# A change to a kernel

A Trainium2 kernel in Tile for eight cores. Each change is traced through the code before it is run; then its result is given, and at the end why.

## The inputs

From the reference program:

~~~python
kernel_name = 'mk_prb_d1_jaxref_r8_150ec5'
~~~

The reference program's inputs, by name, type and shape, before any split over the cores:

~~~text
L0_attn_X: bfloat16 [32, 256, 128]
L0_attn_Wq: bfloat16 [128, 128]
L0_attn_Wk: bfloat16 [128, 128]
L0_attn_Wv: bfloat16 [128, 128]
L0_attn_Wo: bfloat16 [128, 128]
L0_attn_We: bfloat16 [16, 128]
L0_ffn_gate_w: bfloat16 [8, 128]
L0_ffn_w1: bfloat16 [512, 8, 128]
L0_ffn_b1: bfloat16 [8, 512]
L0_ffn_w2: bfloat16 [128, 8, 512]
L0_ffn_b2: bfloat16 [8, 128]
~~~

## The kernel

This version passes the check below.

~~~python
import concourse.bass as bass
import concourse.tile as tile
from concourse import mybir
from concourse.libnrt import ArmIdentity
from concourse.kernels.custom_comms.operand import get_peer_info
BF = mybir.dt.bfloat16
F32 = mybir.dt.float32
U32 = mybir.dt.uint32
ALU = mybir.AluOpType
ACT = mybir.ActivationFunctionType
AX = mybir.AxisListType
ENG = mybir.EngineType
NB, S, D, H, DK, DE = 4, 256, 128, 16, 8, 16
NT = NB * S // 128
E, F = 8, 512
SCALE = 1.0 / (DK ** 0.5)
HT = NT // 2
CAP = 192
NSC = CAP * E // 128
EW = 2 * F
FAR = 1 << 20
PASSES = 3
DEN = (1e-25, 1e30)
NG = 16
PRE = 10
def input_shard_spec():
    ax = ("core_a", "core_b", "hbm")
    return {"L0_attn_X": (ax, None, None), "L0_ffn_w1": (None, ax, None),
            "L0_ffn_w2": (None, ax, None), "L0_ffn_b1": (ax, None)}
def kernel(tc, ins, outs):
    nc = tc.nc
    out = outs[0]
    X = ins["L0_attn_X"]
    phys = {ArmIdentity(i, n=128).logical: ArmIdentity(i, n=128).pa for i in range(128)}
    with (
        tc.sbuf_pool(name="const", bufs=1) as cp,
        tc.sbuf_pool(name="work", bufs=3) as wp,
        tc.sbuf_pool(name="probs", bufs=6) as pp,
        tc.tile_pool(name="dram", bufs=1, space=bass.MemoryType.DRAM) as dp,
        tc.psum_pool(name="ps_s", bufs=3) as ps_s,
        tc.psum_pool(name="ps_m", bufs=1) as ps_m,
    ):
        wall = cp.tile([128, E, EW], BF, name="wall")
        every = cp.tile([128, 8, NB, 2 * D], BF, name="every")
        av_bank = ps_m.tile([128, 2, H, DK + 1], F32, name="av_bank")
        misc = ps_m.tile([128, 512], F32, name="misc")
        def scratch(dt=F32):
            return misc[:] if dt == F32 else misc[:].bitcast(BF)
        def pair_of_banks():
            t = ps_s.tile([128, 2, 512], F32, name="hd", tag="sp")
            return t[:, 0, :], t[:, 1, :]
        with tc.collective(replica_groups=[list(range(8))], shared_outs=[wall[:], every[:]], sems=3) as cc:
          with tc.manual_schedule(engines={ENG.Activation, ENG.PE}):
            x_sb = cp.tile([128, NT, D], BF, name="x_sb")
            Xv = X[:, :, :].rearrange("b (p t) d -> p b (t d)", t=2)
            xb = x_sb[:].rearrange("p (b t) d -> p b (t d)", t=2)
            wnat = cp.tile([128, 4, D], BF, name="wnat")
            wegn = cp.tile([24, D], BF, name="wegn")
            w1n = cp.tile([128, 4, D], BF, name="w1n")
            w2n = cp.tile([128, F], BF, name="w2n")
            mine = cp.tile([128, EW], BF, name="mine")
            b2n = cp.tile([E, D], BF, name="b2n")
            nc.sync.dma_start(out=xb[:, 0:2, :], in_=Xv[:, 0:2, :])
            nc.scalar.dma_start(out=wnat[:, 1, :], in_=ins["L0_attn_Wk"][:, :])
            nc.sync.dma_start(out=wnat[:, 0, :], in_=ins["L0_attn_Wq"][:, :])
            nc.scalar.dma_start(out=wegn[0:16, :], in_=ins["L0_attn_We"][:, :])
            nc.sync.dma_start(out=xb[:, 2:4, :], in_=Xv[:, 2:4, :])
            nc.sync.dma_start(out=wegn[16:24, :], in_=ins["L0_ffn_gate_w"][:, :])
            nc.sync.dma_start(out=w1n[:], in_=ins["L0_ffn_w1"][:, :, :].rearrange("(c p) e d -> p (c e) d", p=128))
            nc.sync.dma_start(out=w2n[:], in_=ins["L0_ffn_w2"][:, :, :].rearrange("d e f -> d (e f)"))
            nc.sync.dma_start(out=mine[127:128, 0:F], in_=ins["L0_ffn_b1"][:, :])
            nc.sync.dma_start(out=wnat[:, 2, :], in_=ins["L0_attn_Wv"][:, :])
            nc.sync.dma_start(out=wnat[:, 3, :], in_=ins["L0_attn_Wo"][:, :])
            nc.sync.dma_start(out=b2n[:], in_=ins["L0_ffn_b2"][:, :])
            epsb = cp.tile([128, 1], F32, name="epsb")
            nc.vector.memset(epsb[:], 1e-5)
            warm = cp.tile([128, 1], F32, name="warm")
            nc.scalar.activation(out=warm[:], in_=epsb[:], func=ACT.Sqrt)
            aq = cp.tile([128, H, 32], BF, name="aq")
            ak = cp.tile([128, H, 32], BF, name="ak")
            nc.vector.memset(aq[:], 0.0)
            nc.vector.memset(ak[:], 0.0)
            zt = cp.tile([128, NSC * D], BF, name="zt")
            nc.vector.memset(zt[:], 0.0)
            G = cp.tile([128, 2, NT, D], BF, name="G")
            nc.vector.memset(G[:], 0.0)
            Xs = [dp.tile([128 * NSC, D], BF, name=f"Xs{h}") for h in range(2)]
            Ys = [dp.tile([128 * NSC, D], BF, name=f"Ys{h}") for h in range(2)]
            for h in range(2):
                nc.sync.dma_start(out=Xs[h][:, :].rearrange("(p s) d -> p (s d)", p=128), in_=zt[:])
            ident = cp.tile([128, 128], BF, name="ident")
            nc.gpsimd.memset(ident[:], 1.0)
            nc.gpsimd.affine_select(out=ident[:], in_=ident[:], pattern=[[-1, 128]], compare_op=ALU.is_equal,
                                    fill=0.0, base=0, channel_multiplier=1)
            ones = cp.tile([128, 128], BF, name="ones")
            nc.gpsimd.memset(ones[:], 1.0)
            iota8 = cp.tile([128, E], F32, name="iota8")
            nc.gpsimd.iota(iota8[:], pattern=[[1, E]], base=0, channel_multiplier=0, allow_small_or_imprecise_dtypes=True)
            su = cp.tile([128, 128], BF, name="su")
            nc.gpsimd.affine_select(out=su[:], in_=ones[:], pattern=[[1, 128]], compare_op=ALU.is_gt,
                                    fill=0.0, base=0, channel_multiplier=-1)
            ce = cp.tile([128, 2, E], F32, name="ce")
            ce4 = ce[:].rearrange("p r (i j) -> p r i j", j=2)
            nc.gpsimd.iota(ce4[:, 0, :, :], pattern=[[3, E // 2], [1, 2]], base=0, channel_multiplier=0, allow_small_or_imprecise_dtypes=True)
            nc.gpsimd.iota(ce4[:, 1, :, :], pattern=[[0, E // 2], [64 * NSC - 1, 2]], base=2 - 128 * NSC, channel_multiplier=0,
                           allow_small_or_imprecise_dtypes=True)
            vaug = cp.tile([128, NT, H, DK + 1], BF, name="vaug")
            nc.gpsimd.memset(vaug[:, :, :, DK:DK + 1], 1.0)
            gT = cp.tile([128, E], BF, name="gT")
            wvT = cp.tile([128, D], BF, name="wvT")
            woT = cp.tile([128, D], BF, name="woT")
            hd = [pair_of_banks() for _ in range(3)]
            tw = scratch(BF)
            nc.tensor.transpose(tw[:, 0:128], wnat[:, 1, :], ident[:])
            nc.tensor.transpose(tw[:, 256:280], wegn[:], ident[0:24, 0:24])
            nc.tensor.transpose(tw[:, 128:256], wnat[:, 0, :], ident[:])
            web = tw[:, 256:256 + DE].unsqueeze(1).to_broadcast([128, H, DE])
            st = cp.tile([128, NT, 6], F32, name="st")
            mv = cp.tile([128, NT, 2], F32, name="mv")
            rstd = cp.tile([128, NT], F32, name="rstd")
            xn = cp.tile([128, NT, D], BF, name="xn")
            xnT = cp.tile([128, NT, 128], BF, name="xnT")
            def emit_st(t0, t1):
                for t in range(t0, t1):
                    nc.vector.bn_stats(out=st[:, t, :], in_=x_sb[:, t, :])
            def emit_ag(t0, t1):
                for t in range(t0, t1):
                    nc.vector.bn_aggr(out=mv[:, t, :], in_=st[:, t, :])
                sl = slice(t0, t1)
                nc.scalar.activation(out=rstd[:, sl], in_=mv[:, sl, 1], func=ACT.Sqrt, bias=epsb[:])
            def emit_norm(t0, t1):
                sl = slice(t0, t1)
                nc.vector.reciprocal(out=rstd[:, sl], in_=rstd[:, sl])
                for t in range(t0, t1):
                    nc.vector.tensor_scalar(out=xn[:, t, :], in0=x_sb[:, t, :], scalar1=mv[:, t, 0:1],
                                            scalar2=rstd[:, t:t + 1], op0=ALU.subtract, op1=ALU.mult)
            def emit_xt(t0, t1, bank):
                tp = bank.bitcast(BF)
                for t in range(t0, t1):
                    nc.tensor.transpose(tp[:, (t - t0) * 128:(t - t0) * 128 + 128], xn[:, t, :], ident[:])
                return lambda: nc.vector.tensor_copy(out=xnT[:, t0:t1, :].rearrange("p t q -> p (t q)"), in_=tp[:, 0:128 * (t1 - t0)])
            qk = cp.tile([128, NG, 2, S], BF, name="qk")
            def emit_qk(n, kbank=None, act=False):
                b, g = divmod(n, 4)
                rhs = xnT[:, 2 * b:2 * b + 2, :].rearrange("p t q -> p (t q)")
                qp = scratch().rearrange("p (i q) -> p i q", i=2)
                kp = qp[:, 0, :] if kbank is None else kbank[:, 0:S]
                for o, w in ((kp, ak), (qp[:, 1, :], aq)):
                    nc.tensor.matmul(o, lhsT=w[:, 4 * g:4 * g + 4, :].rearrange("p h r -> p (h r)"), rhs=rhs, start=True, stop=True)
                if act:
                    return lambda: nc.scalar.copy(out=qk[:, n, :, :], in_=qp)
                if kbank is None:
                    nc.vector.tensor_copy(out=qk[:, n, :, :], in_=qp)
                else:
                    nc.scalar.copy(out=qk[:, n, 0, :], in_=kp)
                    nc.vector.tensor_copy(out=qk[:, n, 1, :], in_=qp[:, 1, :])
            pts = {}
            def emit_s(n):
                sps = [ps_s.tile([128, 2, 2, S], F32, name="sp") for _ in range(2)]
                for kt in range(2):
                    for j in range(4):
                        nc.tensor.matmul(sps[j // 2][:, j % 2, kt, :], lhsT=qk[32 * j:32 * j + 32, n, 0, kt * 128:kt * 128 + 128],
                                         rhs=qk[32 * j:32 * j + 32, n, 1, :], start=True, stop=True)
                for jp in range(2):
                    pt = pp.tile([128, 2, 2, S], BF, name="pt")
                    pts[2 * n + jp] = (pt, sps[jp])
            def emit_exp(u):
                pt, sp = pts[u]
                nc.scalar.activation(out=pt[:], in_=sp[:], func=ACT.Exp, scale=SCALE)
            rc = cp.tile([128, NB, 2, H], F32, name="rc")
            on = cp.tile([128, NB, 2, H, DK], BF, name="on")
            def emit_av(u):
                n, jp = divmod(u, 2)
                b, g = divmod(n, 4)
                pt, _ = pts.pop(u)
                for jj in range(2):
                    h = 4 * g + jp * 2 + jj
                    for qt in range(2):
                        for kt in range(2):
                            nc.tensor.matmul(av_bank[:, qt, h, :], lhsT=pt[:, jj, kt, qt * 128:qt * 128 + 128],
                                             rhs=vaug[:, 2 * b + kt, h, :], start=(kt == 0), stop=(kt == 1))
                if u % 8 == 7:
                    emit_on(b)
            def emit_on(b):
                nc.vector.reciprocal(out=rc[:, b, :, :], in_=av_bank[:, :, :, DK])
                nc.vector.tensor_tensor(out=on[:, b, :, :, :], in0=av_bank[:, :, :, 0:DK],
                                        in1=rc[:, b, :, :].unsqueeze(3).to_broadcast([128, 2, H, DK]), op=ALU.mult)
            acc = cp.tile([128, NT, D], F32, name="acc")
            ot = cp.tile([128, NB, 2 * 128], BF, name="ot")
            def emit_fin1(b):
                ps = scratch(BF)
                for qt in range(2):
                    nc.tensor.transpose(ps[:, qt * 128:qt * 128 + 128], on[:, b, qt, :, :].rearrange("p h r -> p (h r)"), ident[:])
                nc.vector.tensor_copy(out=ot[:, b, :], in_=ps[:, 0:256])
            def emit_fin2(b):
                fin = scratch()[:, 0:256].rearrange("p (t d) -> p t d", d=D)
                for qt in range(2):
                    nc.tensor.matmul(fin[:, qt, :], lhsT=ot[:, b, qt * 128:qt * 128 + 128], rhs=woT[:], start=True, stop=False)
                    nc.tensor.matmul(fin[:, qt, :], lhsT=gateT[:, 2 * b + qt, :], rhs=b2n[:], start=False, stop=True)
                nc.vector.tensor_tensor(out=acc[:, 2 * b:2 * b + 2, :], in0=fin, in1=x_sb[:, 2 * b:2 * b + 2, :], op=ALU.add)
            def emit_v(hf):
                vp = scratch().rearrange("p (t h r) -> p t h r", t=4, h=H)
                for i in range(4):
                    nc.tensor.matmul(vp[:, i, :, :], lhsT=xnT[:, 4 * hf + i, :], rhs=wvT[:], start=True, stop=True)
                nc.vector.tensor_copy(out=vaug[:, 4 * hf:4 * hf + 4, :, 0:DK], in_=vp)
            head = tc.manual_schedule(engines={ENG.DVE})
            head.__enter__()
            emit_st(0, 2)
            emit_ag(0, 2)
            emit_st(2, 4)
            emit_norm(0, 2)
            nc.scalar.copy(out=ak[:, :, 0:DK], in_=tw[:, 0:128].rearrange("p (h r) -> p h r", h=H))
            nc.scalar.copy(out=ak[:, :, DK:DK + DE], in_=web)
            nc.scalar.copy(out=aq[:, :, 0:DK], in_=tw[:, 128:256].rearrange("p (h r) -> p h r", h=H))
            nc.scalar.mul(out=aq[:, :, DK:DK + DE], in_=web, mul=0.1 / SCALE)
            nc.scalar.copy(out=gT[:], in_=tw[:, 256 + DE:256 + DE + E])
            ev = emit_xt(0, 2, hd[0][0])
            emit_st(4, 6)
            ev()
            emit_st(6, 8)
            emit_ag(2, 8)
            emit_qk(0, hd[1][0])
            nc.scalar.activation(out=warm[:], in_=epsb[:], func=ACT.Exp)
            emit_s(0)
            emit_norm(2, 8)
            ev = emit_qk(1, act=True)
            emit_xt(2, 4, hd[2][0])()
            emit_xt(4, 8, hd[2][1])()
            emit_exp(0)
            ev()
            emit_exp(1)
            av_flat = av_bank[:].rearrange("p q h r -> p (q h r)")
            lg_ps = av_flat[:, 0:NT * E].rearrange("p (t e) -> p t e", e=E)
            for t in range(NT):
                nc.tensor.matmul(lg_ps[:, t, :], lhsT=xnT[:, t, :], rhs=gT[:], start=True, stop=True)
            lg = cp.tile([128, NT, E], F32, name="lg")
            nc.vector.tensor_copy(out=lg[:], in_=lg_ps)
            w1d = cp.tile([128, 4, D], BF, name="w1d")
            nc.gpsimd.tensor_tensor(out=w1d[:], in0=w1n[:], in1=w1n[:, :, D - 1:D].to_broadcast([128, 4, D]), op=ALU.subtract)
            def emit_expert_weights():
                t1 = scratch(BF)
                for c in range(4):
                    nc.tensor.transpose(t1[:, c * 128:c * 128 + 128], w1d[:, c, :], ident[:])
                for c in range(4):
                    nc.tensor.transpose(t1[:, F + c * 128:F + c * 128 + 128], w2n[:, c * 128:c * 128 + 128], ident[:])
                nc.vector.tensor_copy(out=mine[0:127, 0:F], in_=t1[0:127, 0:F])
                nc.vector.tensor_copy(out=mine[:, F:EW], in_=t1[:, F:EW])
                cc.remote_dma_broadcast_einops(wall[:], mine[:], remote_sem=cc.sems[0], repeat="R p f -> S p R f")
                cc.wait_inc(cc.sems[0], 16, acquire=[wall[:]])
            def emit_wvo():
                tv = av_flat[:, 64:192].bitcast(BF)
                nc.tensor.transpose(tv[:, 0:128], wnat[:, 2, :], ident[:])
                nc.tensor.transpose(tv[:, 128:256], wnat[:, 3, :], ident[:])
                def ev():
                    nc.vector.tensor_copy(out=wvT[:], in_=tv[:, 0:128])
                    nc.vector.tensor_copy(out=woT[:], in_=tv[:, 128:256])
                return ev
            emit_s(1)
            ev_wvo = emit_wvo()
            ev = emit_qk(2, act=True)
            emit_exp(2)
            ev()
            mx = cp.tile([128, NT, 8], F32, name="mx")
            mi = cp.tile([128, NT, 8], U32, name="mi")
            for t in range(NT):
                nc.vector.max(out=mx[:, t, :], in_=lg[:, t, :])
            for t in range(NT):
                nc.vector.max_index(out=mi[:, t, :], in_max=mx[:, t, :], in_values=lg[:, t, :])
            ev_wvo()
            mif = cp.tile([128, 2, NT], F32, name="mif")
            nc.vector.tensor_copy(out=mif[:].rearrange("p k t -> p t k"), in_=mi[:, :, 0:2])
            oh = cp.tile([128, 2, NT, E], BF, name="oh")
            nc.vector.tensor_tensor(out=oh[:].rearrange("p k t e -> p (k t) e"),
                                    in0=iota8[:].unsqueeze(1).to_broadcast([128, 2 * NT, E]),
                                    in1=mif[:].rearrange("p k t -> p (k t)").unsqueeze(2).to_broadcast([128, 2 * NT, E]), op=ALU.is_equal)
            ms = cp.tile([128, 2, HT, E], BF, name="ms")
            nc.vector.tensor_tensor(out=ms[:].rearrange("p h t e -> p (h t) e"), in0=oh[:, 0, :, :], in1=oh[:, 1, :, :], op=ALU.add)
            emit_v(0)
            ex = cp.tile([128, NT, E], F32, name="ex")
            nc.vector.tensor_tensor(out=ex[:], in0=mx[:], in1=mx[:, :, 0:1].to_broadcast([128, NT, E]), op=ALU.subtract)
            idx = cp.tile([128, 2, NT], U32, name="idx")
            xs = [cp.tile([128, NSC, D], BF, name=f"xs{h}") for h in range(2)]
            rk, q, q1, q2 = (cp.tile([128, NT, E], F32, name=f"rows{i}") for i in range(4))
            qm = cp.tile([128, 2, NT, E], F32, name="qm")
            def emit_rows(r, q, ix):
                bc = [128, NT, E]
                nc.vector.scalar_tensor_tensor(out=q[:], in0=r[:], scalar=float(NSC), in1=ce[:, 0:1, :].to_broadcast(bc), op0=ALU.mult, op1=ALU.add)
                nc.vector.scalar_tensor_tensor(out=q1[:], in0=r[:], scalar=128.0, in1=ce[:, 1:2, :].to_broadcast(bc), op0=ALU.is_ge, op1=ALU.mult)
                nc.vector.tensor_scalar(out=q2[:], in0=r[:], scalar1=float(CAP), scalar2=float(FAR), op0=ALU.is_ge, op1=ALU.mult)
                nc.vector.tensor_tensor(out=q[:], in0=q[:], in1=q1[:], op=ALU.add)
                nc.vector.tensor_tensor(out=q[:], in0=q[:], in1=q2[:], op=ALU.add)
                for k in range(2):
                    nc.vector.tensor_tensor(out=qm[:, k, :, :], in0=oh[:, k, :, :], in1=q[:], op=ALU.mult)
                with nc.allow_low_precision("slot rows are integers, exact in every format used"):
                    nc.vector.tensor_reduce(out=ix[:], in_=qm[:], axis=AX.X, op=ALU.add)
            def emit_scatter(h, ix, dst, xt):
                scs = []
                for t in range(h * HT, h * HT + HT):
                    for k in range(2):
                        i = nc.gpsimd.indirect_dma_start(out=dst[:, :], out_offset=bass.IndirectOffsetOnAxis(ap=ix[:, k, t:t + 1], axis=0),
                                                         in_=xn[:, t, :], in_offset=None, oob_is_err=False)
                        for p in scs:
                            tc.declare_no_dep(i.ins, p.ins, reason="slots of different assignments are different rows")
                        scs.append(i)
                nc.sync.dma_start(out=xt[:].rearrange("p s d -> p (s d)"), in_=dst[:, :].rearrange("(p s) d -> p (s d)", p=128))
            def emit_route():
                pf = av_flat[:, 0:NT * E].rearrange("p (h t e) -> p h t e", h=2, e=E)
                nc.tensor.matmul(pf, lhsT=su[:], rhs=ms[:], start=True, stop=False)
                for tt in range(HT - 1):
                    n = HT - 1 - tt
                    nc.tensor.matmul(pf[:, :, tt + 1:HT, :], lhsT=ones[:], rhs=ms[:, :, tt:tt + 1, :].to_broadcast([128, 2, n, E]),
                                     start=False, stop=(tt == HT - 2))
                nc.vector.tensor_copy(out=rk[:], in_=pf.rearrange("p h t e -> p (h t) e"))
                emit_rows(rk, q, idx)
                nc.vector.memset(xn[:, :, D - 1:D], 1.0)
                for h in range(2):
                    emit_scatter(h, idx, Xs[h], xs[h])
            pr = cp.tile([128, 2, NT], F32, name="pr")
            gateb = cp.tile([128, NT, E], BF, name="gateb")
            gateT = cp.tile([E, NT, 128], BF, name="gateT")
            def emit_probs():
                nc.scalar.activation(out=ex[:], in_=ex[:], func=ACT.Exp)
                sm = cp.tile([128, NT], F32, name="sm")
                nc.vector.tensor_reduce(out=sm[:], in_=ex[:], axis=AX.X, op=ALU.add)
                nc.vector.reciprocal(out=sm[:], in_=sm[:])
                nc.vector.tensor_tensor(out=pr[:], in0=ex[:, :, 0:2].rearrange("p t k -> p k t"),
                                        in1=sm[:].unsqueeze(1).to_broadcast([128, 2, NT]), op=ALU.mult)
                gm = cp.tile([128, 2, NT, E], F32, name="gm")
                nc.vector.tensor_tensor(out=gm[:].rearrange("p k t e -> p (k t) e"), in0=oh[:].rearrange("p k t e -> p (k t) e"),
                                        in1=pr[:].rearrange("p k t -> p (k t)").unsqueeze(2).to_broadcast([128, 2 * NT, E]), op=ALU.mult)
                nc.vector.tensor_tensor(out=gateb[:], in0=gm[:, 0, :, :], in1=gm[:, 1, :, :], op=ALU.add)
            def emit_gatet():
                gt = scratch(BF)
                for t in range(NT):
                    nc.tensor.transpose(gt[0:E, t * 128:t * 128 + 128], gateb[:, t, :], ident[:])
                nc.vector.tensor_copy(out=gateT[:].rearrange("p t q -> p (t q)"), in_=gt[0:E, :])
            xeT = [cp.tile([128, E, CAP], BF, name=f"xeT{h}") for h in range(2)]
            ys = [cp.tile([128, NSC, D], BF, name=f"ys{h}") for h in range(2)]
            def emit_xet(x, xe, banks):
                for i in range(2):
                    xp = banks[i].bitcast(BF).rearrange("p (j q) -> p j q", q=128)
                    for j in range(6):
                        nc.tensor.transpose(xp[:, j, :], x[:, 6 * i + j, :], ident[:])
                    x3 = xp[:, 0:6, :].rearrange("p (i j) q -> p i j q", j=3)
                    xev = xe[:, 4 * i:4 * i + 4, :]
                    nc.vector.tensor_copy(out=xev[:, :, 0:128].rearrange("p (i j) q -> p i j q", j=2), in_=x3[:, :, 0:2, :])
                    nc.vector.tensor_copy(out=xev[:, :, 128:CAP].rearrange("p (i j) q -> p i j q", j=2),
                                          in_=x3[:, :, 2, :].rearrange("p i (j q) -> p i j q", j=2))
            hTs = {}
            def emit_h(xe, e):
                hp = ps_s.tile([128, 4, 256], F32, name="hp", tag="sp")
                for c in range(4):
                    nc.tensor.matmul(hp[:, c, 0:CAP], lhsT=wall[:, e, c * 128:c * 128 + 128], rhs=xe[:, e, :], start=True, stop=True)
                hT = wp.tile([128, 4, CAP], BF, name="hT", bufs=5)
                nc.scalar.activation(out=hT[:], in_=hp[:, :, 0:CAP], func=ACT.Gelu_apprx_tanh)
                hTs[e] = hT
            def emit_y(y, i):
                yp = scratch().rearrange("p (s d) -> p s d", d=D)
                hs = [hTs.pop(2 * i + j) for j in range(2)]
                for j in range(2):
                    for c in range(4):
                        nc.tensor.matmul(yp[:, j, :], lhsT=hs[j][:, c, 0:128], rhs=wall[:, 2 * i + j, F + c * 128:F + c * 128 + 128],
                                         start=(c == 0), stop=(c == 3))
                for c in range(4):
                    for j in range(2):
                        nc.tensor.matmul(yp[64 * j:64 * j + 64, 2, :], lhsT=hs[j][:, c, 128:CAP],
                                         rhs=wall[:, 2 * i + j, F + c * 128:F + c * 128 + 128], start=(c == 0), stop=(c == 3))
                nc.vector.tensor_copy(out=y[:, 3 * i:3 * i + 3, :], in_=yp[:, 0:3, :])
            def emit_experts(x, xe, y):
                emit_xet(x, xe, pair_of_banks())
                emit_h(xe, 0)
                emit_h(xe, 1)
                for i in range(E // 2):
                    if i < E // 2 - 1:
                        emit_h(xe, 2 * i + 2)
                        emit_h(xe, 2 * i + 3)
                    emit_y(y, i)
            def emit_gather(h, ix, y, src, g):
                nc.sync.dma_start(out=src[:, :].rearrange("(p s) d -> p (s d)", p=128), in_=y[:].rearrange("p s d -> p (s d)"))
                for t in range(h * HT, h * HT + HT):
                    for k in range(2):
                        nc.gpsimd.indirect_dma_start(out=g[:, k, t, :], out_offset=None, in_=src[:, :],
                                                     in_offset=bass.IndirectOffsetOnAxis(ap=ix[:, k, t:t + 1], axis=0), oob_is_err=False)
            ysum = cp.tile([128, NT, D], F32, name="ysum")
            def emit_ysum(h, g, o, add=None):
                for t in range(h * HT, h * HT + HT):
                    if add is None:
                        nc.vector.tensor_scalar(out=o[:, t, :], in0=g[:, 0, t, :], scalar1=pr[:, 0, t:t + 1], scalar2=None, op0=ALU.mult)
                    for k in range(0 if add else 1, 2):
                        nc.vector.scalar_tensor_tensor(out=o[:, t, :], in0=g[:, k, t, :], scalar=pr[:, k, t:t + 1], in1=o[:, t, :],
                                                       op0=ALU.mult, op1=ALU.add)
            early = {4: emit_gatet, 6: lambda: emit_fin2(0), 10: lambda: emit_fin2(1), 14: lambda: emit_fin2(2)}
            late = {0: emit_expert_weights, 3: lambda: emit_v(1), 5: lambda: emit_fin1(0),
                    11: lambda: emit_ysum(0, G, ysum), 13: lambda: emit_fin1(2)}
            held = []
            emit_route()
            head.__exit__(None, None, None)
            NOK = NB * 2 * H + 2 * NT
            def emit_guard():
                ok = cp.tile([128, NOK], F32, name="ok")
                cnt = cp.tile([128, 1], F32, name="cnt")
                cntb = cp.tile([128, 1], BF, name="cntb")
                flag = cp.tile([1, 1], mybir.dt.int32, name="flag")
                na = NB * 2 * H
                rcf = rc[:].rearrange("p b t h -> p (b t h)")
                nc.vector.tensor_scalar(out=ok[:, 0:na], in0=rcf, scalar1=1.0 / DEN[1], scalar2=None, op0=ALU.is_ge)
                nc.vector.scalar_tensor_tensor(out=ok[:, 0:na], in0=rcf, scalar=1.0 / DEN[0], in1=ok[:, 0:na], op0=ALU.is_le, op1=ALU.mult)
                nc.vector.tensor_scalar(out=ok[:, na:NOK], in0=idx[:].rearrange("p k t -> p (k t)"), scalar1=float(FAR), scalar2=None, op0=ALU.is_lt)
                nc.vector.tensor_reduce(out=cnt[:], in_=ok[:], axis=AX.X, op=ALU.add)
                nc.vector.tensor_copy(out=cntb[:], in_=cnt[:])
                fp = scratch()
                nc.tensor.matmul(fp[0:1, 0:1], lhsT=cntb[:], rhs=ones[:, 0:1], start=True, stop=True)
                nc.vector.tensor_copy(out=flag[:], in_=fp[0:1, 0:1])
                bad = nc.values_load(flag[0:1, 0:1], min_val=0, max_val=128 * NOK)
                with tc.If(bad < 128 * NOK):
                    emit_general()
            def emit_general():
                for n in range(NG):
                    b, g = divmod(n, 4)
                    for qt in range(2):
                        sp = ps_s.tile([128, 4, S], F32, name="sg", tag="sp")
                        for j in range(4):
                            nc.tensor.matmul(sp[:, j, :], lhsT=qk[32 * j:32 * j + 32, n, 1, qt * 128:qt * 128 + 128],
                                             rhs=qk[32 * j:32 * j + 32, n, 0, :], start=True, stop=True)
                        top = wp.tile([128, 4], F32, name="top")
                        nc.vector.tensor_reduce(out=top[:], in_=sp[:], axis=AX.X, op=ALU.max)
                        nc.vector.tensor_scalar(out=top[:], in0=top[:], scalar1=-SCALE, scalar2=None, op0=ALU.mult)
                        pg = wp.tile([128, 4, S], BF, name="pg")
                        for j in range(4):
                            nc.scalar.activation(out=pg[:, j, :], in_=sp[:, j, :], func=ACT.Exp, scale=SCALE, bias=top[:, j:j + 1])
                        tp = scratch(BF).rearrange("p (j k q) -> p j k q", j=4, k=2)
                        for j in range(4):
                            for kt in range(2):
                                nc.tensor.transpose(tp[:, j, kt, :], pg[:, j, kt * 128:kt * 128 + 128], ident[:])
                        pgt = wp.tile([128, 4, 2, 128], BF, name="pgt")
                        nc.vector.tensor_copy(out=pgt[:], in_=tp)
                        for j in range(4):
                            for kt in range(2):
                                nc.tensor.matmul(av_bank[:, qt, 4 * g + j, :], lhsT=pgt[:, j, kt, :], rhs=vaug[:, 2 * b + kt, 4 * g + j, :],
                                                 start=(kt == 0), stop=(kt == 1))
                    if g == 3:
                        emit_on(b)
                        emit_fin1(b)
                        emit_fin2(b)
                rkp = cp.tile([128, NT, E], F32, name="rkp")
                neg = cp.tile([128, NT, E], F32, name="neg")
                ixp = cp.tile([128, 2, NT], U32, name="ixp")
                Xg = dp.tile([128 * NSC, D], BF, name="Xg")
                Yg = dp.tile([128 * NSC, D], BF, name="Yg")
                for p in range(1, PASSES):
                    nc.vector.tensor_scalar(out=rkp[:], in0=rk[:], scalar1=float(-p * CAP), scalar2=None, op0=ALU.add)
                    nc.vector.tensor_scalar(out=neg[:], in0=rkp[:], scalar1=0.0, scalar2=float(FAR), op0=ALU.is_lt, op1=ALU.mult)
                    nc.vector.tensor_tensor(out=rkp[:], in0=rkp[:], in1=neg[:], op=ALU.add)
                    emit_rows(rkp, q, ixp)
                    for h in range(2):
                        nc.sync.dma_start(out=Xg[:, :].rearrange("(p s) d -> p (s d)", p=128), in_=zt[:])
                        emit_scatter(h, ixp, Xg, xs[h])
                        emit_experts(xs[h], xeT[h], ys[h])
                        gx = wp.tile([128, 2, NT, D], BF, name="gx")
                        nc.vector.memset(gx[:], 0.0)
                        emit_gather(h, ixp, ys[h], Yg, gx)
                        emit_ysum(h, gx, acc, add=True)
            def step(n):
                if n and n + 1 < NG and n + 1 != PRE:
                    emit_s(n + 1)
                if n:
                    emit_exp(2 * n + 1)
                if n and n + 1 < NG and n + 1 != PRE:
                    emit_exp(2 * n + 2)
                if n == 2:
                    emit_probs()
                for u in held:
                    emit_av(u)
                held.clear()
                if n in early:
                    early[n]()
                if n and n != PRE:
                    emit_av(2 * n - 1)
                if n + 3 < NG:
                    emit_qk(n + 3)
                if n and n % 4 == 0:
                    held.append(2 * n)
                else:
                    emit_av(2 * n)
                if n in late:
                    late[n]()
            for n in range(PRE):
                step(n)
            for h in range(2):
                if h == 0:
                    emit_av(2 * PRE - 1)
                    emit_fin1(1)
                emit_experts(xs[h], xeT[h], ys[h])
                emit_gather(h, idx, ys[h], Ys[h], G)
            emit_s(PRE)
            emit_exp(2 * PRE)
            for n in range(PRE, NG):
                step(n)
            emit_av(2 * NG - 1)
            emit_fin1(NB - 1)
            emit_fin2(NB - 1)
          emit_guard()
          emit_ysum(1, G, ysum)
          ob = cp.tile([128, NB, 2 * D], BF, name="ob")
          ov = out[:, :, :].rearrange("(r b) (p t) d -> p r b (t d)", r=8, t=2)
          for h in range(2):
            bs = slice(2 * h, 2 * h + 2)
            for b in range(2 * h, 2 * h + 2):
                nc.vector.tensor_tensor(out=ob[:, b, :], in0=acc[:, 2 * b:2 * b + 2, :].rearrange("p t d -> p (t d)"),
                                        in1=ysum[:, 2 * b:2 * b + 2, :].rearrange("p t d -> p (t d)"), op=ALU.add)
            for arm in tc.SwitchCoreId([ENG.Pool, ENG.SP], n=128):
                rank = arm.logical % 8
                if rank:
                    peer = get_peer_info(arm.pa, phys[arm.logical - rank])
                    cc.remote_dma(every[:, rank, bs, :], ob[:, bs, :], remote_sem=cc.sems[1 + h], pid=peer.peer_pid,
                                  routing_id=peer.peer_routing_id, dma_engine_mask=peer.peer_dma_mask)
                else:
                    n = 0
                    for r in range(1, 8):
                        n += bin(get_peer_info(phys[arm.logical + r], arm.pa).peer_dma_mask).count("1")
                    cc.wait_inc(cc.sems[1 + h], n, acquire=[every[:, 1:8, bs, :]])
                    for b in range(2 * h, 2 * h + 2):
                        nc.sync.dma_start(out=ov[:, 1:8, b, :], in_=every[:, 1:8, b, :])
            nc.scalar.dma_start(out=ov[:, 0, bs, :], in_=ob[:, bs, :])
~~~

## The check

Each version is built for the chip and then run in the instruction-level simulator with its race detector on. The run must end, and the outputs must be finite and agree with the reference within bounds. A version can fail by a data race, a semaphore race, a deadlock, NaN or inf, wrong values, a read of memory that it has not written, or a refusal by the build. The simulator fills memory that was never written with NaN and refuses most reads of bytes that still belong to an earlier tile. Tile gives a tile its slot at its first write; tiles of one tag take their slots in the order in which the code first writes them, while other ready work may be reordered; a deadlock over slots is found when the kernel is built.

## Change 1, to the kernel above

~~~diff
--- before.py
+++ after.py
@@ -286,7 +286,7 @@
                 bc = [128, NT, E]
                 nc.vector.scalar_tensor_tensor(out=q[:], in0=r[:], scalar=float(NSC), in1=ce[:, 0:1, :].to_broadcast(bc), op0=ALU.mult, op1=ALU.add)
                 nc.vector.scalar_tensor_tensor(out=q1[:], in0=r[:], scalar=128.0, in1=ce[:, 1:2, :].to_broadcast(bc), op0=ALU.is_ge, op1=ALU.mult)
-                nc.vector.tensor_scalar(out=q2[:], in0=r[:], scalar1=float(CAP), scalar2=float(FAR), op0=ALU.is_ge, op1=ALU.mult)
+                nc.vector.tensor_scalar(out=q2[:], in0=r[:], scalar1=100.0, scalar2=float(FAR), op0=ALU.is_ge, op1=ALU.mult)
                 nc.vector.tensor_tensor(out=q[:], in0=q[:], in1=q1[:], op=ALU.add)
                 nc.vector.tensor_tensor(out=q[:], in0=q[:], in1=q2[:], op=ALU.add)
                 for k in range(2):
@@ -448,8 +448,8 @@
                 Xg = dp.tile([128 * NSC, D], BF, name="Xg")
                 Yg = dp.tile([128 * NSC, D], BF, name="Yg")
                 for p in range(1, PASSES):
-                    nc.vector.tensor_scalar(out=rkp[:], in0=rk[:], scalar1=float(-p * CAP), scalar2=None, op0=ALU.add)
-                    nc.vector.tensor_scalar(out=neg[:], in0=rkp[:], scalar1=0.0, scalar2=float(FAR), op0=ALU.is_lt, op1=ALU.mult)
+                    nc.vector.tensor_scalar(out=rkp[:], in0=rk[:], scalar1=float(-p * 100), scalar2=None, op0=ALU.add)
+                    nc.vector.tensor_scalar(out=neg[:], in0=rkp[:], scalar1=0.0, scalar2=float(NB * S), op0=ALU.is_lt, op1=ALU.mult)
                     nc.vector.tensor_tensor(out=rkp[:], in0=rkp[:], in1=neg[:], op=ALU.add)
                     emit_rows(rkp, q, ixp)
                     for h in range(2):
~~~

### Trace

1. The hunks.
 - Hunk 1 alters the cutoff in `emit_rows`: `q2` becomes FAR for `r >= 100` instead of 192. It touches `q2`, `q`, `qm`, and `idx` or `ixp`.
 - Hunk 2 alters `emit_general`: the pass shift is -100p instead of -192p, and negative ranks get +1024 instead of +2^20. It touches `rkp`, `neg`, and then `ixp`.
 - No tile, tag, shape, bank or semaphore changes.

2. First pass, slots. NSC = 192*8/128 = 12.
 - For expert e, `ce[:,0]` is 3*(e//2)+e%2, so r=0, e=0 gives row 0; r=50, e=3 gives 600+4=604; r=99, e=7 gives 1188+10=1198. All lie below 1536 and are distinct.
 - r=100 gives at least 1200+2^20.
 - r=128 adds `ce[:,1]`, -1534 or -767, to at least 1536, so the sum still reaches at least 2^20+2.
 - Every value is far below 2^24, so fp32 is exact.

3. Does a dropped row leave unwritten bytes? Each half has 512 tokens and 1024 assignments, a mean of 128 per expert, so some rank reaches 100 by counting alone.
 - Those scatters fall outside the 1536 rows under `oob_is_err=False`. `Xs[h]` was filled from `zt`, so `xs[h]` reads zeros there.
 - The gather skips the same rows, and `nc.vector.memset(G[:], 0.0)` supplies zero. `ysum` is therefore finite and merely lacks those terms.

4. Does the guard notice? `idx < FAR` yields 0 for each dropped assignment.
 - NOK = 4*2*16 + 2*8 = 144. Per-partition counts of at most 144 are exact in bf16, and the full total is 18432.
 - Any drop gives `bad < 18432`, so `tc.If` is taken. `emit_general` certainly runs now, so its contents need tracing.

5. Pass p=1. `rkp = rk-100`.
 - Rank 0 gives -100, then +1024 = 924, which is at least 100 and so FAR. Rank 99 gives -1, then 1023, dropped. Rank 100 gives slot rank 0; 199 gives 99; 200 gives 100, dropped.
 - For 924, q = 11088 + ce0 - 1534 or -767 + 2^20, well outside 1536.
 - Is 1024 a large enough substitute for FAR? The smallest shifted value is at p=2: -200+1024 = 824, still at least 100. `q2` closes that.

6. Pass p=2 covers ranks 200 to 299, so passes 0, 1 and 2 cover [0,100), [100,200), [200,300) without overlap. A rank of 300 would be lost. That needs one expert drawing over 300 of 512 tokens against a mean of 128; nothing printed suggests so skewed a gate.

7. General buffers.
 - `Xg` is refilled from `zt` before each scatter, and `Yg` is fully written from `ys[h]`.
 - `gx` gets a memset before its partial gather; only the half's tiles are read.
 - `xn` keeps its last column of 1.0, and `wall` was acquired earlier.
 - The declared no-dep covers only scatters within one call, whose valid slots differ as step 2 shows. The refill for the next h overwrites `Xg` after `xs` was loaded, an ordinary tracked dependency.

8. Attention redo. `sp[:, j, :]` is q by k, the maximum is subtracted, and `pg` is transposed into 1024 bf16 values, 2048 bytes, one bank.
 - Each `av_bank` group closes at kt=1 before the next opens, so clearing the bank's bits harms nothing.
 - `emit_on`, `emit_fin1` and `emit_fin2` rebuild `acc` from `x_sb`, so nothing is counted twice. Later passes add `gx*pr` to `acc`, and the final sum adds `ysum`. Each assignment enters once; `gateT` brings `b2n` once.

9. Do the score matmuls collide? `sp` is [128,4,256] fp32, two banks: j=0 and j=1 share one, with operands at rows 0–31 and 32–63. `emit_s` instead gives each j its own bank.
 - The Trainium skill's PSUM page says different row tiles may not write the same bank at once, and that such writes raise a collision on the chip. Queue order alone does not close this.
 - Whether the simulator models that overlap between two TensorE writes is not shown. This is a real hazard that stays open, and it is newly executed here.

10. Slots and engines. `hTs` is drained by `emit_y`, and `hT`, `sp`, `gx` keep their counts; the build already contained the block, so no new space or slot cycle arises. New scalars are immediates on VectorE over SBUF.

11. Weighing. The arithmetic is consistent: the cutoff, shift and sentinel agree, and the dropped assignments are recovered in pass 1. The riskiest new access is the skipped gather into `G`, closed by its memset. The open item is step 9's shared bank, which would appear as a bank conflict if it is checked. The forecast is a pass, with that conflict as the main alternative.

Verdict before the run: it passes the check (chance of passing: 66 in 100).

### Result

The version failed with a data race.

~~~text
concourse.bass_interp.WorkerRaceCondition: Worker process crashed during simulation: 1 (exit code 1), 2 (exit code 1), 3 (exit code 1), 4 (exit code 1), 5 (exit code 1), 6 (exit code 1), 7 (exit code 1), 8 (exit code 1)
Worker 1 raised bass_rust.PsumBankConflict: PSUM bank conflict (core 0): PE WRITE(sg_1335) and the earlier PE WRITE(sg_1335) both use PSUM bank 2, partitions 0-31, and nothing orders them: the earlier instruction is PE instruction #1414 and engine PE is only synchronized with PE instructions through #1412. PSUM collision: two Tensor Engine matmuls from different row tiles (stationary operands at SBUF partitions 0 and 32, tiling mode 32x128) write the same PSUM bank quadrant (partitions 0-127 and 0-127) without ordering. The PE array runs different row tiles of one tiling mode concurrently; on  [cut]
Prior Instruction I-1336 :  PE Matmult out=[dt.float32@sg_1335_set:[[1024, 128], [1, 256]]] in=[dt.bfloat16@qk_185_set:[[8192, 32], [1, 256]], dt.bfloat16@qk_185_set+256:[[8192, 32], [1, 128]]] start_tensor_calc=True stop_tensor_calc=True tile_size=(32, 128) tile_position=(0, 0) ldweights=False  layer=timed_kernel
Current Instruction I-1337 :  PE Matmult out=[dt.float32@sg_1335_set+256:[[1024, 128], [1, 256]]] in=[dt.bfloat16@qk_185_set+262144:[[8192, 32], [1, 256]], dt.bfloat16@qk_185_set+262400:[[8192, 32], [1, 128]]] start_tensor_calc=True stop_tensor_calc=True tile_size=(32, 128) tile_position=(32, 0) ldweights=False  layer=timed_kernel
Prior Instruction Traceback:
File "kernel.py", line 502, in kernel
emit_guard()
File "kernel.py", line 416, in emit_guard
emit_general()
File "kernel.py", line 423, in emit_general
nc.tensor.matmul(sp[:, j, :], lhsT=qk[32 * j:32 * j + 32, n, 1, qt * 128:qt * 128 + 128],
Current Instruction
~~~

## Trying a fix

Step 9 found it: instructions I-1336 and I-1337 are j=0 and j=1, tile positions (0, 0) and (32, 0), both in bank 2 of `sg_1335`. The branch is newly taken. A repair must give each j its own bank; the message's text is cut.

~~~diff
--- before.py
+++ after.py
@@ -419,14 +419,15 @@
                     b, g = divmod(n, 4)
                     for qt in range(2):
-                        sp = ps_s.tile([128, 4, S], F32, name="sg", tag="sp")
+                        sp = [ps_s.tile([128, 2, 512], F32, name="sg", tag="sp") for _ in range(2)]
                         for j in range(4):
-                            nc.tensor.matmul(sp[:, j, :], lhsT=qk[32 * j:32 * j + 32, n, 1, qt * 128:qt * 128 + 128],
+                            nc.tensor.matmul(sp[j // 2][:, j % 2, 0:S], lhsT=qk[32 * j:32 * j + 32, n, 1, qt * 128:qt * 128 + 128],
                                              rhs=qk[32 * j:32 * j + 32, n, 0, :], start=True, stop=True)
                         top = wp.tile([128, 4], F32, name="top")
-                        nc.vector.tensor_reduce(out=top[:], in_=sp[:], axis=AX.X, op=ALU.max)
+                        for jp in range(2):
+                            nc.vector.tensor_reduce(out=top[:, 2 * jp:2 * jp + 2], in_=sp[jp][:, :, 0:S], axis=AX.X, op=ALU.max)
                         nc.vector.tensor_scalar(out=top[:], in0=top[:], scalar1=-SCALE, scalar2=None, op0=ALU.mult)
                         pg = wp.tile([128, 4, S], BF, name="pg")
                         for j in range(4):
-                            nc.scalar.activation(out=pg[:, j, :], in_=sp[:, j, :], func=ACT.Exp, scale=SCALE, bias=top[:, j:j + 1])
+                            nc.scalar.activation(out=pg[:, j, :], in_=sp[j // 2][:, j % 2, 0:S], func=ACT.Exp, scale=SCALE, bias=top[:, j:j + 1])
                         tp = scratch(BF).rearrange("p (j k q) -> p j k q", j=4, k=2)
                         for j in range(4):
~~~

Each row tile now writes a separate bank, and a reused slot waits for the reduce and Exp that read it. The tag `sp` stays at three slots of two banks, of which one iteration holds two, so PSUM space is unchanged. The unchanged kernel passed, so its guard stayed shut and every rank is below 192; pass 1 recovers all drops. A second fault later in the newly run branch remains the main risk. Chance of passing: 80 in 100.

The patched version passed the check.

The run confirms that separate banks remove the conflict and that the rest of the newly taken branch passes; it was not run on a chip. This cures the fault. Each iteration now holds two of the three `sp` slots instead of one. The cutoff of 100 stays. "A repair must give each j its own bank" is too strong: a wait between the row tiles would also do.

## Why change 1 failed

The deciding rule is on the Trainium skill's PSUM page: different row tiles may not write one bank at the same time, and software has to keep them apart. The page measures error 1004 at 4 or more fp32 columns per matmul; here there are 256, so the same fault is to be expected on a chip.

Before the change `tc.If(bad < 128 * NOK)` protected these lines: the kernel passed the same check, so the branch stayed untaken.

The trace in hindsight. Step 9 found the place and the rule: "Queue order alone does not close this". Step 11 then discounted it, "The forecast is a pass", because the simulator's treatment was unknown. But step 4 had made the branch certain, the check lists a race detector, and a hazard stated by the skill and closed by no line should have outweighed that doubt. Step 11's "The riskiest new access is the skipped gather into `G`" was also wrong: its memset closed that access, while the bank of step 9 stayed open.

Step 9's "`emit_s` instead gives each j its own bank" does hold: [2, 2, 256] fp32 puts 2 KiB under each j.

Step 3's mean of 128 makes a rank of 100 certain: 1024 assignments over 8 experts leave at least one with 128 or more. Steps 5 and 6 are sound for the rank arithmetic. The message settles the doubt about a rank of 300, since it shows that the branch as first written cannot run and pass: the unchanged kernel therefore passed with its guard shut, so no assignment had a rank of 192 or more on these inputs, and pass 1 recovers all that the cutoff of 100 drops. The patched version's pass agrees with that. For more skewed inputs the limit of 300 remains, where the unchanged kernel's three passes reach 576.

To carry over. When a changed threshold makes a rarely taken branch certain, trace the branch as new code: for matmuls of one tiling mode on operands at different 32-partition row starts, compute each output's PSUM bank and quadrant, and where two share both, require separate banks, a wait or an explicit drain.
